# A change to a kernel

A Trainium2 kernel in raw Bass. Each change is traced through the code before it is run; then its result is given, and at the end why.

## The inputs

The reference program's inputs, by name, type and shape:

~~~text
x: float32 [8, 512, 256]
ctx_1024: float32 [8, 512, 256]
mask_Bx1xSxS2_ik1: int32 [8, 1, 512, 512]
mask_Bx1x1xS2_ff0: float32 [8, 1, 1, 512]
L0_xattn_Wv: float32 [256, 256]
L0_xattn_bv: float32 [256]
L0_xattn_Wk: float32 [256, 256]
L0_xattn_bk: float32 [256]
L0_xattn_Wq: float32 [256, 256]
L0_xattn_bq: float32 [256]
L0_xattn_Wo: float32 [256, 256]
L0_xattn_bo: float32 [256]
L0_ffn_W_router: float32 [256, 4]
L0_ffn_W1: float32 [4, 256, 1024]
L0_ffn_b1: float32 [4, 1024]
L0_ffn_Wo: float32 [1024, 256]
L0_ffn_bo: float32 [256]
L0_ffn_ln_gamma: float32 [256]
L0_ffn_ln_beta: float32 [256]
L1_xattn_ln_g: float32 [256]
L1_xattn_ln_b: float32 [256]
L1_xattn_w_in: float32 [1024, 256]
L1_xattn_wp_w1: float32 [128, 256]
L1_xattn_wp_b1: float32 [128]
L1_xattn_wp_ln_g: float32 [128]
L1_xattn_wp_ln_b: float32 [128]
L1_xattn_wp_w2: float32 [3, 128]
L1_xattn_wp_b2: float32 [3]
L1_xattn_w_out: float32 [256, 1024]
L1_xattn_b_out: float32 [256]
L1_ffn_gate_w: float32 [16, 256]
L1_ffn_up_w: float32 [16, 1024, 256]
L1_ffn_up_b: float32 [16, 1024]
L1_ffn_gw: float32 [16, 1024, 256]
L1_ffn_gb: float32 [16, 1024]
L1_ffn_down_w: float32 [16, 256, 1024]
L1_ffn_down_b: float32 [16, 256]
L1_ffn_sh_gate_w: float32 [512, 256]
L1_ffn_sh_up_w: float32 [512, 256]
L1_ffn_sh_down_w: float32 [256, 512]
L2_xattn_Wq: float32 [256, 256]
L2_xattn_bq: float32 [256]
L2_xattn_Wk: float32 [256, 256]
L2_xattn_bk: float32 [256]
L2_xattn_Wv: float32 [256, 256]
L2_xattn_bv: float32 [256]
L2_xattn_Wo: float32 [256, 256]
L2_xattn_bo: float32 [256]
L2_ffn_w1: float32 [256, 1024]
L2_ffn_b1: float32 [1024]
L2_ffn_w2: float32 [1024, 256]
L2_ffn_b2: float32 [256]
L3_xattn_Wq: float32 [256, 256]
L3_xattn_bq: float32 [256]
L3_xattn_Wkv: float32 [256, 512]
L3_xattn_bkv: float32 [512]
L3_xattn_Wp: float32 [256, 256]
L3_xattn_bp: float32 [256]
L3_ffn_Wg: float32 [256, 8]
L3_ffn_We: float32 [8, 256, 256]
L3_ffn_be: float32 [8, 256]
~~~

## The kernel

This version passes the check below. Parts that the changes do not touch are left out, as marked.

~~~python
from contextlib import ExitStack, contextmanager
import concourse.bass as bass
from concourse import mybir
from concourse.alu_op_type import AluOpType as ALU
ACT = mybir.ActivationFunctionType
F32 = mybir.dt.float32
BF16 = mybir.dt.bfloat16
F32R = mybir.dt.float32r
I32 = mybir.dt.int32
U32 = mybir.dt.uint32
AX_X = mybir.AxisListType.X
P = 128
B = 8
S = 512
D = 256
N_TOK = B * S
TB = S // P
NT = N_TOK // P
# ... lines 19 to 23 left out
def batch_loop(nc, count, sems, build_body):
    with nc.Fori(0, count) as b:
        with nc.Block() as block:
            build_body(block, b)
        for s in sems:
            nc.sync.sem_clear(s)
        nc.all_engine_barrier()
@contextmanager
def stage_semaphores(nc, prefix):
    taken = []
    with ExitStack() as held:
# ... lines 35 to 38 left out
        for s in taken:
            nc.sync.sem_clear(s)
        nc.all_engine_barrier()
def chained(eng, sem, base=0):
    count = [0]
    def link(ins):
        count[0] += 1
        ins.then_inc(sem, 1)
        eng.wait_ge(sem, base + count[0])
    link.count = lambda: count[0]
    return link
# ... lines 50 to 59 left out
    sb = lambda n, s, d=F32: ctx.enter_context(nc.sbuf_tensor(prefix + n, s, d))
# ... lines 61 to 75 left out
        last = nc.vector.bn_stats(f.stats[:, t, :], tile_of(t))
    link(last)
    for t in range(TB):
        last = nc.vector.bn_aggr(f.meanvar[:, t, :], f.stats[:, t, :])
    link(last)
    nc.vector.tensor_scalar(f.var[:], f.meanvar[:, :, 1], eps, None, ALU.add).then_inc(f.var_ready, 1)
def ln_apply(nc, dve, link, f, tile_of, done=1):
# ... lines 83 to 96 left out
def load_split(nc, prefix, items):
    MOST = 2048
    with ExitStack() as ctx:
# ... lines 100 to 106 left out
        with nc.Block() as block:
            @block.sync
            def _(sp):
                for n, (src, _, _) in enumerate(items):
# ... lines 111 to 114 left out
            def _(act):
                for n, (_, high, _) in enumerate(items):
# ... lines 117 to 119 left out
            def _(dve):
                for n, (_, high, low) in enumerate(items):
# ... lines 122 to 124 left out
def product(nc, out, pairs, start=True, stop=True, **kw):
    for n, ((wh, wl), (xh, xl)) in enumerate(pairs):
        nc.tensor.matmul(out, wh, xh, start=start and n == 0, stop=False, **kw)
        nc.tensor.matmul(out, wh, xl, start=False, stop=False, **kw)
        last = nc.tensor.matmul(out, wl, xh, start=False, stop=stop and n == len(pairs) - 1, **kw)
    return last
UNROLL = 2
def batches(eng, step):
    with eng.Fori(0, B // UNROLL) as i:
# ... lines 134 to 137 left out
        sb = lambda n, s, d=F32: ctx.enter_context(nc.sbuf_tensor(prefix + n, s, d))
# ... lines 139 to 190 left out
def moe_top2(nc, A, G):
    E = 8
    UNITS = TB * E // 2
    RING = 4
    with ExitStack() as ctx:
        sb = lambda n, s, d=F32: ctx.enter_context(nc.sbuf_tensor("m3_" + n, s, d))
        psum = lambda n, s, d=F32: ctx.enter_context(nc.psum_tensor("m3_" + n, s, d))
# ... lines 198 to 206 left out
        lower = sb("lower", [P, E, E])
# ... lines 208 to 214 left out
        logits_ready, shifted, exp_ready, y_ready, y_used, chain = (
            sem(n) for n in ("logits_ready", "shifted", "exp_ready", "y_ready", "y_used", "chain"))
        CHAINED = 12 + UNITS
# ... lines 218 to 223 left out
        lower_triangle(nc, lower, E, lower_set)
        with ExitStack() as tmp:
            both_parts(nc, tmp, G, "m3_", A["L3_ffn_be"].rearrange("e d -> (e d)"), be2, ones2)
        with nc.Block() as block:
# ... lines 228 to 257 left out
            def _(dve):
# ... lines 259 to 261 left out
                def step(b, u):
                    link = chained(dve, chain, b * CHAINED)
# ... lines 264 to 267 left out
                    nc.vector.tensor_tensor(gate[:], logits, mx[:].unsqueeze(2).to_broadcast([P, TB, E]),
# ... lines 269 to 272 left out
                    link(nc.vector.tensor_tensor(gate[:], ex[:], rz[:].unsqueeze(2).to_broadcast([P, TB, E]), ALU.mult))
                    rank_experts(nc, link, gate, rank, cmp, eq, lower, E)
# ... lines 275 to 277 left out
                    link(nc.vector.tensor_tensor(disp[:], picked[:], rtotal[:].unsqueeze(2).to_broadcast([P, TB, E]), ALU.mult))
# ... lines 279 to 290 left out
                    assert link.count() == CHAINED, link.count()
                batches(dve, step)
def both_parts(nc, ctx, G, prefix, vector, out2, ones2):
    n = vector.shape[0]
    sb = lambda name, s, d=F32: ctx.enter_context(nc.sbuf_tensor(prefix + name, s, d))
# ... lines 296 to 298 left out
    with nc.Block() as block:
# ... lines 300 to 303 left out
        def _(dve):
            link = chained(dve, step)
            link(nc.vector.memset(rest[:], 1.0))
            link(nc.vector.tensor_copy(ones2[:], rest[:, 0:1].to_broadcast([2, ones2.shape[1]])))
# ... lines 308 to 312 left out
def lower_triangle(nc, lower, E, lower_set):
    with nc.Block() as block:
        @block.gpsimd
        def _(pool):
            nc.gpsimd.memset(lower[:], 1.0).then_inc(lower_set, 1)
            pool.wait_ge(lower_set, 1)
            nc.gpsimd.affine_select(out=lower[:], in_=lower[:], compare_op=ALU.is_gt, fill=0.0, base=0,
                                    pattern=[[1, E], [-1, E]], channel_multiplier=0).then_inc(lower_set, 1)
            pool.wait_ge(lower_set, 2)
def rank_experts(nc, link, score, rank, cmp, eq, lower, E):
    for t in range(TB):
        rows = score[:, t, :].unsqueeze(1).to_broadcast([P, E, E])
        cols = score[:, t, :].unsqueeze(2).to_broadcast([P, E, E])
        nc.vector.tensor_tensor(cmp[:, t], rows, cols, ALU.is_gt)
        last = nc.vector.tensor_tensor(eq[:, t], rows, cols, ALU.is_equal)
    link(last)
    for t in range(TB):
        last = nc.vector.tensor_tensor(eq[:, t], eq[:, t], lower[:], ALU.mult)
# ... lines 331 to 333 left out
def moe_top1(nc, A, G):
    E, F = 4, 1024
# ... lines 336 to 338 left out
    with ExitStack() as ctx:
        sb = lambda n, s, d=F32: ctx.enter_context(nc.sbuf_tensor("m0_" + n, s, d))
        psum = lambda n, s, d=F32: ctx.enter_context(nc.psum_tensor("m0_" + n, s, d))
# ... lines 342 to 354 left out
        lower = sb("lower", [P, E, E])
# ... lines 356 to 370 left out
        h_free, parts_free, y_taken, y_stats_done, y_stats_seen, y_var_ready, y_std_ready, chain, tail_chain = (
            sem(n) for n in ("h_free", "parts_free", "y_taken", "y_stats_done", "y_stats_seen", "y_var_ready", "y_std_ready",
                             "chain", "tail_chain"))
        with ExitStack() as tmp:
            b1_whole = tmp.enter_context(nc.sbuf_tensor("m0_b1_whole", [ROWS, F], F32))
            b1_high = tmp.enter_context(nc.sbuf_tensor("m0_b1_high", [ROWS, F], F32R))
            with nc.Block() as block:
# ... lines 378 to 386 left out
                def _(dve):
                    link = chained(dve, chain)
# ... lines 389 to 395 left out
            nc.sync.sem_clear(chain)
            nc.all_engine_barrier()
        lower_triangle(nc, lower, E, consts_set)
        xe_h, xe_l = sb("xe_h", [P, E, KD, S], F32R), sb("xe_l", [P, E, KD, S], F32R)
        with nc.Block() as block:
# ... lines 401 to 416 left out
        CHAINED = 4
        TAIL = 6
        with nc.Block() as block:
            @block.tensor
            def _(pe):
# ... lines 422 to 444 left out
                def step(b, u):
# ... lines 446 to 458 left out
                    def output(m):
# ... lines 460 to 462 left out
                        for t in range(TB):
                            cols = slice(t * P, (t + 1) * P)
                            last = product(nc, psY[:, t, :], [((h_h[:, m % 2, cols], h_l[:, m % 2, cols]),
                                                               (wo_h[:, m, :], wo_l[:, m, :]))], start=(m == 0 and t % 2 == 0),
                                           stop=(m == MF - 1), skip_group_check=True)
# ... lines 468 to 510 left out
            def _(dve):
# ... lines 512 to 518 left out
                def route(n):
# ... lines 520 to 522 left out
                    link = chained(dve, chain, n * CHAINED)
                    rank_experts(nc, link, logits, rank, cmp, eq, lower, E)
                    assert link.count() == CHAINED, link.count()
# ... lines 526 to 540 left out
                def step(b, u):
# ... lines 542 to 561 left out
                    link = chained(dve, tail_chain, b * TAIL)
# ... lines 563 to 583 left out
                    link(nc.vector.tensor_tensor(y[:, u], y[:, u], gamma[:].unsqueeze(1).to_broadcast([P, TB, D]), ALU.mult))
                    tiles = G.X[:, bass.ds(b * TB, TB), :]
                    link(nc.vector.tensor_tensor(tiles, tiles, y[:, u], ALU.add))
                    assert link.count() == TAIL, link.count()
                batches(dve, step)
def pwl_ffn(nc, A, G):
# ... lines 590 to 595 left out
    with ExitStack() as ctx:
        sb = lambda n, s, d=F32: ctx.enter_context(nc.sbuf_tensor("p2_" + n, s, d))
        psum = lambda n, s, d=F32: ctx.enter_context(nc.psum_tensor("p2_" + n, s, d))
# ... lines 599 to 622 left out
        with nc.Block() as block:
# ... lines 624 to 629 left out
        with nc.Block() as block:
            @block.tensor
            def _(pe):
# ... lines 633 to 642 left out
                def step(b, u):
                    for m in range(MF):
# ... lines 645 to 652 left out
                        for t in range(TB):
                            out = psY[:, t, :]
                            if m == 0:
                                nc.tensor.matmul(out, ones2[:, 0:P], b2[:], start=(t % 2 == 0), stop=False, skip_group_check=True)
                            last = nc.tensor.matmul(out, h[:, m % 2, t * P:(t + 1) * P], w2[:, m, :], start=False,
                                                    stop=(m == MF - 1), skip_group_check=True)
# ... lines 659 to 710 left out
            def _(dve):
# ... lines 712 to 729 left out
                def tail(b):
# ... lines 731 to 733 left out
                    tiles = G.X[:, bass.ds(b * TB, TB), :]
# ... lines 735 to 770 left out
def attention_projections(nc, A, G, nm, q_dram, k_dram, v_dram, w, q_scale):
    STORES = 3 * KD * 16
    with ExitStack() as ctx:
        sb = lambda n, s, d=F32: ctx.enter_context(nc.sbuf_tensor(nm + n, s, d))
        psum = lambda n, s, d=F32: ctx.enter_context(nc.psum_tensor(nm + n, s, d))
# ... lines 776 to 795 left out
        with nc.Block() as block:
# ... lines 797 to 811 left out
        def rounds(eng, step):
            with eng.Fori(0, B // 2) as i:
                for u in range(2):
                    step(i * 2 + u, u, i)
        with nc.Block() as block:
            @block.sync
            def _(sp):
                sp.dma_start(cT[:, 0], ctxT[:, :, 0:S]).then_inc(cT_loaded[0], 16)
                def store_parts(third, parts, dram, stored, b, u):
                    sp.wait_ge(third, b + 1)
                    sp.sem_inc(seen, 1)
                    for n in range(3):
                        for k in range(KD):
                            heads = dram[n, bass.ds(b, 1), :, k * P // DH:(k + 1) * P // DH, :]
                            sp.dma_start(heads.rearrange("a d h t -> (a h) d t"), parts[:, u, n, k, :]).then_inc(stored[u], 16)
                def step(b, u, i):
                    sp.wait_ge(cT_low, b + 1)
                    sp.sem_inc(seen, 1)
                    sp.dma_start(cT[:, 1 - u], ctxT[:, :, bass.ds(((b + 1) % B) * S, S)]).then_inc(cT_loaded[1 - u], 16)
                    sp.wait_ge(v_taken, b + 2)
                    sp.sem_inc(seen, 1)
                    sp.dma_start(v_dram[bass.ds(b, 1)].rearrange("a t p c -> p (a t) c"), V[:, u].rearrange("p t h v -> p t (h v)")
# ... lines 834 to 899 left out
            def _(dve):
# ... lines 901 to 909 left out
                def step(b, u, i):
# ... lines 911 to 915 left out
                    nc.vector.tensor_tensor(V[:, u, :, :, 0:DH], psV[:].rearrange("p t (h d) -> p t h d", h=H),
                                            bv[:].rearrange("p (h d) -> p h d", h=H).unsqueeze(1).to_broadcast([P, TB, H, DH]),
# ... lines 918 to 927 left out
def attention(nc, A, G, nm, w, q_scale, hidden=None, added=None):
# ... lines 929 to 934 left out
    with ExitStack() as ctx:
# ... lines 936 to 940 left out
        sb = lambda n, s, d=F32: ctx.enter_context(nc.sbuf_tensor(nm + n, s, d))
        psum = lambda n, s, d=F32: ctx.enter_context(nc.psum_tensor(nm + n, s, d))
# ... lines 943 to 965 left out
        x_full, x_free, oT_ready, bias_added, chain, e0_ready = (
            sem(n) for n in ("x_full", "x_free", "oT_ready", "bias_added", "chain", "e0_ready"))
        turned_out = sem("turned_out")
        mask_loaded, mask_done, pool_chain = sem("mask_loaded"), sem("mask_done"), sem("pool_chain")
        sems = [a_ready, a_used, max_ready, s_ready, exp_done, head_done, pv_done, o_copied, oh_ready, on_ready, x_full,
                x_free, oT_ready, bias_added, chain, e0_ready, turned_out, mask_loaded, mask_done, pool_chain]
        load_weights(nc, [(wo[:], w.Wo.rearrange("(k p) d -> p k d", p=P)), (bo[:], bcast_row(w.bo))], loaded)
        def load_stacks(sp, par, g, count, b):
            heads = slice(g * GH, (g + count) * GH)
            for first, run in RUNS:
                part = Q_PARTS[first]
                for stack, src in ((qs, q_dram[part:part + 1, bass.ds(b, 1), :, heads, :].rearrange("r a d h t -> r (a d) (h t)")
                                    .to_broadcast([run, DH, count * GH * S])),
                                   (ks, k_dram[0:run, bass.ds(b, 1), :, heads, :].rearrange("r a d h t -> r (a d) (h t)"))):
                    sp.dma_start(stack[first * DH:(first + run) * DH, par, heads, :].rearrange("p h t -> p (h t)"), src
                                 ).then_inc(group_loaded[par][g], 16)
            if added is not None:
                src = added_dram[:, bass.ds(b * S, S)].unsqueeze(1).to_broadcast([3, count * GH, S])
                sp.dma_start(ks[mask_row:mask_row + 3, par, heads, :], src).then_inc(group_loaded[par][g], 16)
        def load_values(sp, par, b):
            sp.dma_start(V[:, par].rearrange("p t h v -> p t (h v)"),
                         v_dram[bass.ds(b, 1)].rearrange("a t p c -> p (a t) c")).then_inc(v_loaded[par], 16)
        if added is not None:
            madd, mparts, mrest = sb("madd", [B, S]), sb("mparts", [B, 3, S], BF16), sb("mrest", [B, S])
            with nc.Block() as block:
# ... lines 991 to 998 left out
                def _(dve):
                    link = chained(dve, chain)
                    dve.wait_ge(loaded, 16 * 3)
                    split_parts(nc, link, madd[:], [mparts[:, i, :] for i in range(3)], mrest[:]).then_inc(set_up, 1)
            nc.sync.sem_clear(chain)
            nc.sync.sem_clear(set_up)
            nc.all_engine_barrier()
        if hidden is not None:
            mask, maskT, score = hidden
            m_int = sb("m_int", [P, TB, S], I32)
# ... lines 1009 to 1016 left out
        def load_mask(sp, which, b):
            sp.dma_start(m_int[:], which[bass.ds(b, 1)].rearrange("a p t s -> p (a t) s")).then_inc(mask_loaded, 16)
        def mask_by_query(link, par):
            link(nc.gpsimd.tensor_scalar(hide_q[:, par], m_int[:], 0.0, HIDDEN, ALU.is_equal, ALU.mult))
            return least_maximum(link, par)
        def least_maximum(link, par):
# ... lines 1023 to 1026 left out
            link(nc.gpsimd.tensor_scalar(least[:, par], lower_half[:, :, 0], 0.0, HIDDEN, ALU.is_equal, ALU.mult))
            return nc.gpsimd.tensor_scalar(least[:, par], least[:, par], score, None, ALU.add)
        def mask_by_key(link, par):
            link(nc.gpsimd.tensor_scalar(is_hidden[:], m_int[:], 0.0, None, ALU.is_equal))
# ... lines 1031 to 1044 left out
        def program(block, i, body):
            steps_of_psX = uses_of(body)
            count = {(what, n): k for k, (_, what, n) in enumerate(steps_of_psX)}
# ... lines 1048 to 1054 left out
            def at(step, *whats):
                return [(what, n, k) for k, (s, what, n) in enumerate(steps_of_psX) if s == step and what in whats]
# ... lines 1057 to 1100 left out
            def _(pool):
                link = chained(pool, pool_chain)
# ... lines 1103 to 1115 left out
                for u in range(LONG):
# ... lines 1117 to 1120 left out
                    if hidden is not None:
                        pool.wait_ge(mask_loaded, 16 * (2 * u + 1))
                        pool.wait_ge(x_free, count[("sums", TB * u + TB - 1)] + 1)
# ... lines 1124 to 1131 left out
            def _(pe):
# ... lines 1133 to 1158 left out
                def values(t, kts):
                    u, h = t // H, t % H
                    for kt in kts:
# ... lines 1162 to 1167 left out
                        for q in range(TB):
                            last = nc.tensor.matmul(psO[q * VP:(q + 1) * VP, h % GH, :], V[:, u % PAIR, kt, h, :],
                                                    pT[:, t % 2, kt, q * P:(q + 1) * P], start=(kt == 0), stop=(kt == TB - 1),
                                                    skip_group_check=True)
# ... lines 1172 to 1219 left out
            def _(act):
                for t in range(steps):
# ... lines 1222 to 1248 left out
                    if t % GH == 1 and GH < t <= n_heads + 1:
                        g = t // GH - 1
                        act.wait_ge(pv_done, (g + 1) * GH)
                        if g > 0:
                            act.wait_ge(x_full, count[("heads", g - 1)] + 1)
# ... lines 1254 to 1266 left out
            def _(dve):
                link = chained(dve, chain)
                def split_maxima(n):
                    par, g = a_par(n // NG), n % NG
                    if hidden is not None:
                        link(nc.vector.tensor_tensor(mx[:, par, g], mx[:, par, g], least[:, par].unsqueeze(1).to_broadcast([P, GH, TB]), ALU.max))
                    link(nc.vector.tensor_scalar(nmx[:], mx[:, par, g].rearrange("p j q -> p q j"), -1.0, None, ALU.mult))
                    if n > 0:
                        dve.wait_ge(x_full, count[("max", n - 1)] + 1)
                    split_parts(nc, link, nmx[:], [nparts[:, :, r, :] for r in range(3)], nrest[:]).then_inc(max_ready, 1)
                    dve.wait_ge(max_ready, n + 1)
                def take_output(n, k):
# ... lines 1279 to 1282 left out
                    if hidden is not None:
                        dve.wait_ge(e0_ready, u + 1)
                        weight = e0_of(u)[:, g].unsqueeze(3).to_broadcast([P, GH, TB, VW])
# ... lines 1286 to 1291 left out
                    nc.vector.tensor_tensor(on[:].rearrange("p q (h d) -> p h q d", h=H)[:, heads], oraw[:, :, :, 0:DH],
                                            rden[:].unsqueeze(3).to_broadcast([P, GH, TB, DH]), ALU.mult).then_inc(on_ready, 1)
                def add_out(n, k):
# ... lines 1295 to 1297 left out
                    tiles = G.X[:, bass.ds((first + u) * TB + 2 * r, 2), :]
# ... lines 1299 to 1306 left out
                for t in range(steps):
# ... lines 1308 to 1311 left out
                    if t < n_heads:
# ... lines 1313 to 1316 left out
                        for half in range(2):
# ... lines 1318 to 1322 left out
                            else:
                                for j in range(2):
                                    q = 2 * half + j
                                    last = nc.vector.tensor_tensor_reduce(
                                        out=scored[:, j], in0=psA[:, n % 2, j, :], in1=hide_q[:, par, q, :], scale=1.0, scalar=HIDDEN,
                                        op0=ALU.add, op1=ALU.max, accum_out=mx[:, par, h // GH, h % GH, q:q + 1])
# ... lines 1329 to 1336 left out
        with nc.Block() as block:
            program(block, 0, body=False)
        for s in sems:
            nc.sync.sem_clear(s)
        nc.all_engine_barrier()
        batch_loop(nc, B // LONG, sems, lambda block, i: program(block, i, body=True))
        with nc.Block() as block:
# ... lines 1344 to 1367 left out
LD = 128
# ... lines 1369 to 1372 left out
        sb = lambda n, s, d=F32: ctx.enter_context(nc.sbuf_tensor("l1_" + n, s, d))
# ... lines 1374 to 1386 left out
def cosine_sums(nc, A, G, z_dram, gsum):
    with ExitStack() as ctx:
        sb = lambda n, s, d=F32: ctx.enter_context(nc.sbuf_tensor("l1s_" + n, s, d))
        psum = lambda n, s, d=F32: ctx.enter_context(nc.psum_tensor("l1s_" + n, s, d))
# ... lines 1391 to 1409 left out
        with nc.Block() as block:
# ... lines 1411 to 1416 left out
        def rounds(eng, step):
            with eng.Fori(0, B // 2) as i:
                for u in range(2):
                    step(i * 2 + u, u, i)
        with nc.Block() as block:
            @block.sync
            def _(sp):
                load = lambda b, s: sp.dma_start(cx[:, s], ctx_rows[bass.ds(b, 1)].rearrange("a p t d -> p (a t) d")).then_inc(cx_loaded[s], 16)
                load(0, 0)
                def step(b, u, i):
# ... lines 1427 to 1429 left out
                    for n in range(2):
                        sp.wait_ge(zT_ready[n], b + 2)
                        sp.sem_inc(set_up, 1)
                        sp.dma_start(z_dram[n].rearrange("(k p) t -> p k t", p=P)[:, :, bass.ds(b * S, S)], zT[:, n]).then_inc(z_stored[n], 16)
# ... lines 1434 to 1438 left out
            def _(pe):
                for m in range(KD):
                    nc.tensor.matmul(psG[:, m, 0:P], zeros[:], zeros[:], start=True, stop=False, skip_group_check=True)
                def step(b, u, i):
                    for n, (z, ready) in enumerate(((zk, zk_ready), (zq, zq_ready))):
# ... lines 1444 to 1449 left out
                    for m in range(KD):
                        half = slice(m * P, (m + 1) * P)
                        for out, z, rhs in ((psG[:, m, 0:D], zq, lambda t: zq[:, u, t, :]), (psG[:, m, D:D + 1], zq, lambda t: ones[:]),
                                            (psG[:, m, D + 1:D + 2], zk, lambda t: ones[:])):
                            for t in range(TB):
                                last = nc.tensor.matmul(out, z[:, u, t, half], rhs(t), start=False, stop=False, skip_group_check=True)
# ... lines 1456 to 1473 left out
            def _(pool):
                def step(b, u, i):
                    link = chained(pool, pool_chain, b * 2)
                    for z, x, ready, done in ((zk, nk, nk_ready, zk_ready), (zq, nq, nq_ready, zq_ready)):
                        pool.wait_ge(ready, b + 2)
                        pool.wait_ge(sums_ready, b + 1)
                        g, o = (v[:].unsqueeze(1).to_broadcast([P, TB, D]) for v in (lng, lnb))
# ... lines 1481 to 1484 left out
            def _(dve):
# ... lines 1486 to 1488 left out
                def moments(r, sources, b):
                    for n, source in enumerate(sources):
# ... lines 1491 to 1527 left out
def cosine_weights(nc, A, G, win, gsum, coef, wwh):
    with ExitStack() as ctx:
        sb = lambda n, s, d=F32: ctx.enter_context(nc.sbuf_tensor("l1w_" + n, s, d))
        psum = lambda n, s, d=F32: ctx.enter_context(nc.psum_tensor("l1w_" + n, s, d))
# ... lines 1532 to 1546 left out
        psC = psum("psC", [P, LH, LD])
        psM = psum("psM", [P, S])
        psN = psum("psN", [P, S])
        loaded, step, chain = sem("loaded"), sem("step"), sem("chain")
# ... lines 1551 to 1555 left out
        with nc.Block() as block:
            @block.tensor
            def _(pe):
# ... lines 1559 to 1571 left out
                for h in range(LH):
                    cols = slice(h * LD, (h + 1) * LD)
                    for k in range(KD):
                        last = nc.tensor.matmul(psC[:, h, :], wc[:, k, cols], u[:, k, cols], start=(k == 0), stop=(k == KD - 1))
# ... lines 1576 to 1599 left out
            def _(dve):
                link = chained(dve, chain)
# ... lines 1602 to 1605 left out
                nc.vector.tensor_tensor(wc[:].rearrange("p k (h d) -> p (k h) d", d=LD), w3,
                                        wmean[:].unsqueeze(2).to_broadcast([P, KD * LH, LD]), ALU.subtract).then_inc(to_pe, 1)
# ... lines 1608 to 1614 left out
                link(nc.vector.scalar_tensor_tensor(corr[:], psC[:], 1.0 / N_TOK, offdiag[:].unsqueeze(1).to_broadcast([P, LH, LD]),
# ... lines 1616 to 1646 left out
def cosine_apply(nc, A, G, z_dram, win, wout, bout, coef, wwh):
    KW = LD + 1
    UNITS = 2 * TB
    CHAINED = 11
    with ExitStack() as ctx:
        sb = lambda n, s, d=F32: ctx.enter_context(nc.sbuf_tensor("l1a_" + n, s, d))
        psum = lambda n, s, d=F32: ctx.enter_context(nc.psum_tensor("l1a_" + n, s, d))
# ... lines 1654 to 1670 left out
        f_in_psum, f_taken, stats_done, nsq_ready, norm_ready, rnorm_ready, chain = (
            [sem(n + "_k"), sem(n + "_q")] for n in ("f_in_psum", "f_taken", "stats_done", "nsq_ready", "norm_ready", "rnorm_ready", "chain"))
# ... lines 1673 to 1678 left out
        with nc.Block() as block:
# ... lines 1680 to 1694 left out
        def loop(eng, step):
            with eng.Fori(0, B) as b:
                step(b)
        with nc.Block() as block:
            @block.sync
            def _(sp):
                def load(n, b):
                    sp.dma_start(zT[:, n], z_dram[n].rearrange("(k p) t -> p k t", p=P)[:, :, bass.ds(b * S, S)]).then_inc(z_loaded[n], 16)
# ... lines 1703 to 1716 left out
            def _(pool):
                def step(b):
                    tiles = G.X[:, bass.ds(b * TB, TB), :]
                    nc.gpsimd.tensor_tensor(tiles, tiles, bout[:].unsqueeze(1).to_broadcast([P, TB, D]), ALU.add).then_inc(bias_added, 1)
# ... lines 1721 to 1842 left out
            def _(dve):
# ... lines 1844 to 1848 left out
                def norms(n, f, number):
                    link = chained(dve, chain[n], number * CHAINED)
# ... lines 1851 to 1872 left out
                    assert link.count() == CHAINED, link.count()
                def scaled(n, number):
# ... lines 1875 to 1877 left out
                    for t in range(TB):
                        f = (fk, fq)[n][:, t, :].rearrange("p (h d) -> p h d", h=LH)
                        last = nc.vector.tensor_tensor(f if n else kh[:, t, :, 0:LD], f, rnorm[:, n, t, :].unsqueeze(2).to_broadcast([P, LH, LD]),
# ... lines 1881 to 1893 left out
                def step(b):
# ... lines 1895 to 1913 left out
                    tiles = G.X[:, bass.ds(b * TB, TB), :].rearrange("p (c t) d -> p c (t d)", c=2)
# ... lines 1915 to 1918 left out
CE = 16
CAP = N_TOK // CE * 2
# ... lines 1921 to 1923 left out
SB = 4
def expert_choice(nc, A, G):
    assert CAP == P * SB
# ... lines 1927 to 1937 left out
def shared_expert(nc, A, G, rows_dram, sT_dram, x_dram):
    MF = SHF // P
    with ExitStack() as ctx:
        sb = lambda n, s, d=F32: ctx.enter_context(nc.sbuf_tensor("sh_" + n, s, d))
        psum = lambda n, s, d=F32: ctx.enter_context(nc.psum_tensor("sh_" + n, s, d))
# ... lines 1943 to 1963 left out
        of_batch = lambda dram, b: dram[bass.ds(b, 1)].rearrange("a p t d -> p (a t) d")
        with nc.Block() as block:
            @block.sync
            def _(sp):
# ... lines 1968 to 1971 left out
                def step(b, u):
# ... lines 1973 to 1976 left out
                    sp.dma_start(sT_dram[:, bass.ds(b * S, S)], scoreT[:]).then_inc(scoreT_stored, 16)
                    sp.wait_ge(y_taken, b + 2)
                    sp.dma_start(of_batch(x_b, b), G.X[:, bass.ds(b * TB, TB), :]).then_inc(x_stored, 16)
# ... lines 1980 to 1985 left out
            def _(pe):
                f.tensor_turn(pe, 0, first=True)
                def step(b, u):
                    pe.wait_ge(f.low_ready, b + 1)
                    def output(m):
# ... lines 1991 to 1993 left out
                        for t in range(TB):
                            cols = slice(t * P, (t + 1) * P)
                            last = product(nc, psY[:, t, :], [((h_h[:, m % 2, cols], h_l[:, m % 2, cols]), (wd_h[:, m, :], wd_l[:, m, :]))],
                                           start=(m == 0 and t % 2 == 0), stop=(m == MF - 1), skip_group_check=True)
# ... lines 1998 to 2054 left out
            def _(dve):
# ... lines 2056 to 2060 left out
                def step(b, u):
                    for m in range(MF):
                        n = b * MF + m
                        dve.wait_ge(up_in_psum, n + 1)
                        dve.wait_ge(sg_ready, n + 2)
                        nc.vector.tensor_tensor(h[:, m % 2, :], psU[:, m % 2, :], sg[:, m % 2, :], ALU.mult).then_inc(h_ready, 1)
                        dve.wait_ge(h_high, n + 1)
                        nc.vector.tensor_tensor(h_l[:, m % 2, :], h[:, m % 2, :], h_h[:, m % 2, :].bitcast(F32), ALU.subtract).then_inc(h_low, 1)
                        if m == 0:
                            dve.wait_ge(xn_stored, b * 16 + 16)
                            f.vector_norm(dve, b + 1, b + 1)
                        if m == 2:
                            f.vector_low(dve, b + 1, 1 - u)
                    dve.wait_ge(h_used, (b + 1) * MF + 2)
                    tiles = G.X[:, bass.ds(b * TB, TB), :]
                    nc.vector.tensor_tensor(tiles, tiles, psY[:], ALU.add).then_inc(y_taken, 1)
                batches(dve, step)
# ... lines 2078 to 2097 stand in the diff
        hot_p = sb("hot_p", [P, 2, CE, P], BF16)
        hot_j, numbers = sb("hot_j", [P, NT * CE, SB]), sb("numbers", [P, NT, CE, 2 * SB], BF16)
        zeros = sb("zeros", [P, P], BF16)
        token = sb("token", [P, CE, SB])
        psC, psS, psI = psum("psC", [P, S]), psum("psS", [P, NT, CE]), psum("psI", [P, CE, 2 * SB])
        loaded, iotas, set_up, chain = sem("loaded"), sem("iotas"), sem("set_up"), sem("chain")
        counted, summed = sem("counted"), sem("summed")
        slot_ready, slotT_ready, hot_ready, hot_used, index_ready = (sem(n) for n in ("slot_ready", "slotT_ready", "hot_ready", "hot_used", "index_ready"))
        with nc.Block() as block:
            @block.sync
            def _(sp):
                chunks = sT_dram.rearrange("e (c s) -> c e s", s=S)
                for c in range(CHUNKS):
                    sp.dma_start(s128[c * CE:(c + 1) * CE, :], chunks[c]).then_inc(loaded, 16)
                sp.dma_start(s16[:], sT_dram).then_inc(loaded, 16)
                sp.wait_ge(loaded, 16 * (CHUNKS + 1))
            @block.gpsimd
            def _(pool):
                nc.gpsimd.iota(same_i[:], [[-1, P]], base=P, channel_multiplier=1).then_inc(iotas, 1)
                nc.gpsimd.iota(iota_i[:], [[1, P]], base=0, channel_multiplier=0).then_inc(iotas, 1)
                nc.gpsimd.iota(part_i[:], [[0, 1]], base=0, channel_multiplier=1).then_inc(iotas, 1)
                pool.wait_ge(iotas, 3)
            @block.vector
            def _(dve):
# ... lines 2122 to 2128 stand in the diff
                nc.vector.tensor_copy(iota_p[:], iota_i[:])
                nc.vector.tensor_copy(iota_j[:], iota_i[:, 0:SB])
                nc.vector.tensor_copy(tile_f[:], iota_i[:, 0:NT])
# ... lines 2132 to 2155 stand in the diff
                link = chained(dve, chain)
                t = thr[0:CE, :].bitcast(F32)
                link(nc.vector.tensor_scalar(above[:], s16[:], t, 0.0, ALU.is_gt, ALU.add, accum_out=n_above[:]))
                nc.vector.tensor_scalar(room[:], n_above[:], -1.0, float(CAP), ALU.mult, ALU.add)
                link(nc.vector.tensor_scalar(equal[:], s16[:], t, None, ALU.is_equal))
                link(nc.vector.tensor_tensor_scan(rank[:], equal[:], equal[:], 0.0, ALU.add, ALU.max))
                link(nc.vector.scalar_tensor_tensor(equal[:], rank[:], room[:], equal[:], ALU.is_le, ALU.mult))
                link(nc.vector.tensor_tensor(above[:], above[:], equal[:], ALU.add))
                link(nc.vector.tensor_tensor_scan(rank[:], above[:], above[:], 0.0, ALU.add, ALU.max))
                link(nc.vector.scalar_tensor_tensor(rank[:], rank[:], 2.0 * CAP, above[:], ALU.subtract, ALU.mult))
                nc.vector.tensor_scalar(rank[:], rank[:], 2.0 * CAP - 1.0, None, ALU.add).then_inc(slot_ready, 1)
                dve.wait_ge(slotT_ready, 1)
                link(nc.vector.tensor_copy(slot_i[:], psS[:]))
                link(nc.vector.tensor_scalar(slot[:], slot_i[:], 2, None, ALU.logical_shift_right))
                nc.vector.tensor_copy(slot_p[:], slot[:])
                link(nc.vector.tensor_scalar(slot_i[:], slot_i[:], SB - 1, None, ALU.bitwise_and))
                link(nc.vector.tensor_copy(slot_j[:], slot_i[:]))
                link(nc.vector.tensor_tensor(hot_j[:], slot_j[:].rearrange("p n e -> p (n e)").unsqueeze(2).to_broadcast([P, NT * CE, SB]),
                                             iota_j[:].unsqueeze(1).to_broadcast([P, NT * CE, SB]), ALU.is_equal))
                hot = hot_j[:].rearrange("p (n e) j -> p n e j", e=CE)
                nc.vector.tensor_scalar(numbers[:, :, :, 0:SB], hot, part_f[:], None, ALU.mult)
                link(nc.vector.tensor_tensor(numbers[:, :, :, SB:], hot,
                                             tile_f[:].unsqueeze(2).unsqueeze(3).to_broadcast([P, NT, CE, SB]), ALU.mult))
            @block.tensor
            def _(pe):
                nc.tensor.matmul(psI[:].rearrange("p e j -> p (e j)"), zeros[:], zeros[:], start=True, stop=True)
                pe.wait_ge(slot_ready, 1)
                for c in range(NT):
                    last = nc.tensor.transpose(psS[:, c, :], rank[:, c * P:(c + 1) * P], G.ident[0:CE, 0:CE])
                last.then_inc(slotT_ready, 1)
# ... lines 2186 to 2209 stand in the diff
                nc.vector.tensor_scalar(token[:], psI[:, :, SB:], float(P), None, ALU.mult).then_inc(index_ready, 1)
                dve.wait_ge(index_ready, 1)
                nc.vector.tensor_tensor(index[:], token[:], psI[:, :, 0:SB], ALU.add).then_inc(index_ready, 1)
                dve.wait_ge(index_ready, 2)
def run_experts(nc, A, G, rows_dram, x_dram, index):
    MF = CF // P
    CHUNK = KD * CF // 2
    CHUNKS = 2 * KD + MF * D // CHUNK
    GATHER = 16 * SB
    with ExitStack() as ctx:
        sb = lambda n, s, d=F32: ctx.enter_context(nc.sbuf_tensor("ex_" + n, s, d))
        psum = lambda n, s, d=F32: ctx.enter_context(nc.psum_tensor("ex_" + n, s, d))
        sem = ctx.enter_context(stage_semaphores(nc, "ex_"))
        w_h, w_l = sb("w_h", [P, 2, CHUNKS, CHUNK], F32R), sb("w_l", [P, 2, CHUNKS, CHUNK], F32R)
        whole = G.X[:].rearrange("p n d -> p (n d)")[:, 0:CHUNKS * CHUNK].rearrange("p (c n) -> p c n", c=CHUNKS)
# ... lines 2225 to 2228 left out
        xT_h, xT_l = sb("xT_h", [P, 2, KD, CAP], F32R), sb("xT_l", [P, 2, KD, CAP], F32R)
        weight = sb("weight", [P, SB])
        sg, h = sb("sg", [P, 2, CAP]), sb("h", [P, 2, CAP])
        h_h, h_l = sb("h_h", [P, 2, CAP], F32R), sb("h_l", [P, 2, CAP], F32R)
        y = sb("y", [P, 2, SB, D])
        psT = psum("psT", [P, KD, CAP])
        psU, psG, psY = psum("psU", [P, 2, CAP]), psum("psG", [P, 2, CAP]), psum("psY", [P, SB, D])
# ... lines 2236 to 2246 left out
        def experts(eng, step):
            with eng.Fori(0, CE // 2) as i:
                for u in range(2):
                    step(i * 2 + u, u, i)
        def load_chunk(sp, e, c):
            if c < 2 * KD:
                name, k = ("L1_ffn_gw", "L1_ffn_up_w")[c // KD], c % KD
                src, dst = A[name][bass.ds(e, 1), k * P:(k + 1) * P, :].rearrange("a p f -> p (a f)"), whole[:, c, :]
            else:
                part = MF // 2
                lo = (c - 2 * KD) * part * P
                src = A["L1_ffn_down_w"][bass.ds(e, 1), lo:lo + part * P, :].rearrange("a (m p) d -> p (a m) d", p=P)
                dst = whole[:, c, :].rearrange("p (m d) -> p m d", d=D)
            sp.dma_start(dst, src).then_inc(w_loaded[c], 16)
        def load_bias(sp, e, s):
            src = A["L1_ffn_down_b"][bass.ds(e, 1), :].partition_broadcast(P).rearrange("p a d -> p (a d)")
            sp.dma_start(db[:, s, :], src).then_inc(db_loaded, 16)
        with nc.Block() as block:
# ... lines 2265 to 2284 left out
            def _(pool):
                def get(s):
                    for j in range(SB):
                        nc.gpsimd.indirect_dma_start(out=xg[:, s, j, :], out_offset=None, in_=rows_dram,
                                                     in_offset=bass.IndirectOffsetOnAxis(idx_get[:, s, j:j + 1], 0)).then_inc(gathered[s], 16)
# ... lines 2290 to 2292 left out
                def step(e, u, i):
                    pool.wait_ge(add_ready, e + 1)
                    pool.sem_inc(pool_seen, 1)
                    for j in range(SB):
                        pool.wait_ge(y_ready, e * SB + j + 1)
                        pool.sem_inc(pool_seen, 1)
                        nc.gpsimd.indirect_dma_start(out=x_dram, out_offset=bass.IndirectOffsetOnAxis(idx_add[:, u, j:j + 1], 0),
# ... lines 2300 to 2309 left out
            def _(pe):
# ... lines 2311 to 2328 left out
                def step(e, u, i):
                    for m in range(MF):
# ... lines 2331 to 2342 left out
                        for j in range(SB):
                            last = product(nc, psY[:, j, :], [((h_h[:, m % 2, j * P:(j + 1) * P], h_l[:, m % 2, j * P:(j + 1) * P]),
                                                               (w_h[:, u, c, down], w_l[:, u, c, down]))],
                                           start=(m == 0 and j % 2 == 0), stop=(m == MF - 1), skip_group_check=True)
# ... lines 2347 to 2382 left out
            def _(dve):
# ... lines 2384 to 2409 left out
                def step(e, u, i):
                    for m in range(MF):
# ... lines 2412 to 2418 left out
                        if m == 6:
                            dve.wait_ge(adds_done, e + 1)
                            nc.vector.tensor_copy(idx_add[:, u, :], index[:, bass.ds(e, 1), :].rearrange("p a j -> p (a j)")).then_inc(add_ready, 1)
                            dve.wait_ge(gathered[u], i * GATHER + GATHER)
                            nc.vector.tensor_copy(idx_get[:, u, :], index[:, bass.ds((e + 2) % CE, 1), :].rearrange("p a j -> p (a j)"))
                            nc.vector.tensor_copy(weight[:], xg[:, u, :, bass.ds(e + D, 1)].rearrange("p j a -> p (j a)")).then_inc(weight_ready, 1)
# ... lines 2425 to 2428 left out
                    nc.vector.tensor_tensor(y[:, u], psY[:], db[:, u, :].unsqueeze(1).to_broadcast([P, SB, D]), ALU.add).then_inc(y_taken, 1)
# ... lines 2430 to 2434 left out
def build_program(nc, A, out, stages):
    with ExitStack() as ctx:
        sb = lambda n, s, d=F32: ctx.enter_context(nc.sbuf_tensor(n, s, d))
        sem = lambda n: ctx.enter_context(nc.semaphore(n))
        G = Shared()
        G.X = sb("X", [P, NT, D])
# ... lines 2441 to 2446 left out
        with nc.Block() as block:
# ... lines 2448 to 2462 left out
        with nc.Block() as block:
# ... lines 2464 to 2499 left out
~~~

## The check

Each version is built for the chip and then run in the instruction-level simulator with its race detector on. The run must end, and the outputs must be finite and agree with the reference within bounds. A version can fail by a data race, a semaphore race, a deadlock, NaN or inf, wrong values, a read of memory that it has not written, or a refusal by the build. The simulator fills memory that was never written with NaN and refuses most reads of bytes that still belong to an earlier tile.

## Change 1, to the kernel above

~~~diff
--- before.py
+++ after.py
@@ -2078,20 +2078,20 @@
 def choose_tokens(nc, A, G, sT_dram, index):
     CHUNKS = P // CE
     BITS = 30
-    PASS = 2
     with ExitStack() as ctx:
         sb = lambda n, s, d=F32: ctx.enter_context(nc.sbuf_tensor("ch_" + n, s, d))
         psum = lambda n, s, d=F32: ctx.enter_context(nc.psum_tensor("ch_" + n, s, d))
         sem = ctx.enter_context(stage_semaphores(nc, "ch_"))
-        s128, reached = sb("s128", [P, S]), sb("reached", [P, S])
+        s128, reached = sb("s128", [P, S]), sb("reached", [P, 3, S], BF16)
         same_i, same = sb("same_i", [P, P], I32), sb("same", [P, P])
-        thr, bit, cand, keep = (sb(n, [P, 1], I32) for n in ("thr", "bit", "cand", "keep"))
-        count = sb("count", [P, 1])
+        thr = sb("thr", [P, 1], I32)
+        tries, bits, cand, keep = (sb(n, [P, 4], I32) for n in ("tries", "bits", "cand", "keep"))
+        count = sb("count", [P, 4])
         s16, above, equal, rank = (sb(n, [CE, N_TOK]) for n in ("s16", "above", "equal", "rank"))
         n_above, room = sb("n_above", [CE, 1]), sb("room", [CE, 1])
         slot = sb("slot", [P, NT, CE], I32)
         slot_i = sb("slot_i", [P, NT, CE], I32)
-        slot_p, slot_j = sb("slot_p", [P, NT, CE], BF16), sb("slot_j", [P, NT, CE], BF16)
+        slot_p, slot_j = sb("slot_p", [P, NT, CE]), sb("slot_j", [P, NT, CE], BF16)
         iota_i, iota_p, iota_j = sb("iota_i", [P, P], I32), sb("iota_p", [P, P], BF16), sb("iota_j", [P, SB], BF16)
         part_i, part_f = sb("part_i", [P, 1], I32), sb("part_f", [P, 1])
         tile_f = sb("tile_f", [P, NT])
@@ -2122,7 +2122,10 @@
                 link = chained(dve, chain)
                 nc.vector.memset(thr[:], 0)
                 nc.vector.memset(zeros[:], 0.0)
-                nc.vector.memset(bit[:], 1 << (BITS - 1))
+                upper, lower = 1 << (BITS - 1), 1 << (BITS - 2)
+                for n, (tried, brought) in enumerate(((lower, lower), (upper | lower, lower), (upper, lower), (upper, upper))):
+                    nc.vector.memset(tries[:, n:n + 1], tried)
+                    nc.vector.memset(bits[:, n:n + 1], brought)
                 dve.wait_ge(iotas, 3)
                 link(nc.vector.tensor_scalar(same_i[:], same_i[:], CE - 1, None, ALU.bitwise_and))
                 link(nc.vector.tensor_scalar(same[:], same_i[:], 0.0, None, ALU.is_equal))
@@ -2132,24 +2135,32 @@
                 link(nc.vector.tensor_copy(part_f[:], part_i[:]))
         nc.sync.sem_clear(chain)
         nc.all_engine_barrier()
-        def bit_body(block, i):
+        CHAINED = 5
+        with nc.Block() as block:
             @block.vector
             def _(dve):
-                link = chained(dve, chain)
-                for n in range(PASS):
-                    link(nc.vector.tensor_tensor(cand[:], thr[:], bit[:], ALU.bitwise_or))
-                    nc.vector.tensor_scalar(reached[:], s128[:], cand[:].bitcast(F32), 0.0, ALU.is_ge, ALU.add,
-                                            accum_out=count[:]).then_inc(counted, 1)
-                    dve.wait_ge(summed, n + 1)
-                    link(nc.vector.scalar_tensor_tensor(keep[:], psC[:, 0:1], float(CAP), bit[:], ALU.is_ge, ALU.mult))
-                    nc.vector.tensor_tensor(thr[:], thr[:], keep[:], ALU.bitwise_or)
-                    link(nc.vector.tensor_scalar(bit[:], bit[:], 1, None, ALU.logical_shift_right))
+                with dve.Fori(0, BITS // 2) as i:
+                    link = chained(dve, chain, i * CHAINED)
+                    link(nc.vector.tensor_tensor(cand[:], tries[:], thr[:].to_broadcast([P, 4]), ALU.bitwise_or))
+                    for n in range(3):
+                        last = nc.vector.tensor_scalar(reached[:, n], s128[:], cand[:, n:n + 1].bitcast(F32), 0.0, ALU.is_ge, ALU.add,
+                                                       accum_out=count[:, n:n + 1])
+                    last.then_inc(counted, 1)
+                    dve.wait_ge(summed, i + 1)
+                    link(nc.vector.scalar_tensor_tensor(keep[:], psC[:, 0:4], float(CAP), bits[:], ALU.is_ge, ALU.mult))
+                    nc.vector.tensor_scalar(bits[:], bits[:], 2, None, ALU.logical_shift_right)
+                    link(nc.vector.tensor_tensor(keep[:, 0:2], keep[:, 0:2], keep[:, 2:4], ALU.bitwise_xor))
+                    link(nc.vector.tensor_tensor(keep[:, 0:1], keep[:, 0:1], keep[:, 1:2], ALU.bitwise_xor))
+                    nc.vector.tensor_tensor(thr[:], thr[:], keep[:, 0:1], ALU.bitwise_or)
+                    link(nc.vector.tensor_scalar(tries[:], tries[:], 2, None, ALU.logical_shift_right))
             @block.tensor
             def _(pe):
-                for n in range(PASS):
-                    pe.wait_ge(counted, n + 1)
-                    nc.tensor.matmul(psC[:, 0:1], same[:], count[:], start=True, stop=True).then_inc(summed, 1)
-        batch_loop(nc, BITS // PASS, [chain, counted, summed], bit_body)
+                with pe.Fori(0, BITS // 2) as i:
+                    pe.wait_ge(counted, i + 1)
+                    nc.tensor.matmul(psC[:, 0:3], same[:], count[:, 0:3], start=True, stop=True)
+                    nc.tensor.matmul(psC[:, 3:4], same[:], count[:, 2:3], start=True, stop=True).then_inc(summed, 1)
+        nc.sync.sem_clear(chain)
+        nc.all_engine_barrier()
         with nc.Block() as block:
             @block.vector
             def _(dve):
@@ -2186,24 +2197,26 @@
         nc.sync.sem_clear(chain)
         nc.all_engine_barrier()
         ROUND = 4
-        def place_body(block, i):
+        with nc.Block() as block:
             @block.vector
             def _(dve):
-                for n in range(ROUND):
-                    if n >= 2:
-                        dve.wait_ge(hot_used, n - 1)
-                    where = slot_p[:, bass.ds(i * ROUND + n, 1), :].rearrange("p a e -> p (a e)").unsqueeze(2).to_broadcast([P, CE, P])
-                    nc.vector.tensor_tensor(hot_p[:, n % 2], where, iota_p[:].unsqueeze(1).to_broadcast([P, CE, P]),
-                                            ALU.is_equal).then_inc(hot_ready, 1)
+                dve.sem_inc(hot_used, 2)
+                with dve.Fori(0, NT // ROUND) as i:
+                    for n in range(ROUND):
+                        dve.wait_ge(hot_used, i * ROUND + n + 1)
+                        for e in range(CE):
+                            where = slot_p[:, bass.ds(i * ROUND + n, 1), e:e + 1].rearrange("p a e -> p (a e)")
+                            last = nc.vector.tensor_scalar(hot_p[:, n % 2, e], iota_p[:], where, None, ALU.is_equal)
+                        last.then_inc(hot_ready, 1)
             @block.tensor
             def _(pe):
-                for n in range(ROUND):
-                    pe.wait_ge(hot_ready, n + 1)
-                    for e in range(CE):
-                        last = nc.tensor.matmul(psI[:, e, :], hot_p[:, n % 2, e, :], numbers[:, i * ROUND + n, e, :],
-                                                start=False, stop=False, skip_group_check=True)
-                    last.then_inc(hot_used, 1)
-        batch_loop(nc, NT // ROUND, [hot_ready, hot_used], place_body)
+                with pe.Fori(0, NT // ROUND) as i:
+                    for n in range(ROUND):
+                        pe.wait_ge(hot_ready, i * ROUND + n + 1)
+                        for e in range(CE):
+                            last = nc.tensor.matmul(psI[:, e, :], hot_p[:, n % 2, e, :], numbers[:, i * ROUND + n, e, :],
+                                                    start=False, stop=False, skip_group_check=True)
+                        last.then_inc(hot_used, 1)
         with nc.Block() as block:
             @block.vector
             def _(dve):
~~~

### Trace

1. The diff, in order.
- Declarations: `PASS` goes. `reached` becomes [P, 3, S] BF16, `tries, bits, cand, keep` are [P, 4] I32, `count` is [P, 4] F32, and `slot_p` becomes F32.
- Set-up: the memset of `bit` becomes eight memsets of columns of `tries` and `bits`.
- Bit search: `batch_loop` of 15 trips with two bits in sequence becomes one Block with a `Fori` of 15 on each engine. It touches `chain`, `counted`, `summed`, `psC[:, 0:4]` and `thr`.
- Placing: `batch_loop` of 8 becomes one Block with `Fori` loops. `hot_p` is written by 16 `tensor_scalar` per tile, and `hot_used` is primed by 2.

2. Space. `reached` goes from 2048 to 3072 bytes per partition, `slot_p` from 1024 to 2048, and the small tiles add some tens of bytes. Growth is about 2 KiB. The printed large tiles are `G.X` at 32 KiB, four 16 KiB tiles, and `hot_p`, `numbers` and `hot_j` at 8 KiB each, far from 208 KiB; tiles on left-out lines are not in that sum.

3. Set-up values. `upper` is 2^29 and `lower` is 2^28. Columns of `tries` are 2^28, 3·2^28, 2^29, 2^29; columns of `bits` are 2^28, 2^28, 2^28, 2^29. All are exact in fp32, so the fp32 ALU that the Trainium skill describes for VectorE loses nothing. All four columns are written, and the later links in that block come after them on the same engine. No read of unwritten bytes here.

4. Does the search still compute the same threshold? Call the four keeps k0 to k3: `lower` if count(thr|lower) ≥ 512, `lower` if count(thr|upper|lower) ≥ 512, `lower` if count(thr|upper) ≥ 512, `upper` on the same count. The two XORs give k0^k2^k1^k3.
If `upper` passes, the smaller candidate thr|lower passes as well, k0 and k2 cancel, and the result is `upper` plus k1. If it fails, k1, k2 and k3 are 0 and k0 remains. Both are the greedy two-bit answer. Trip 0 decides bits 29 and 28, trip 7 bits 15 and 14, trip 14 bits 1 and 0. Shifts by 2 of `tries` and `bits` keep the columns in step. The final shift to 0 is unused.

5. DVE order within a trip. `link` wraps cand, the keep product, the first XOR, the second XOR and the `tries` shift: 5, equal to `CHAINED`. Trip 0 waits 1 to 5, trip 7 waits 36 to 40, trip 14 waits 71 to 75. `chain` is cleared and followed by `nc.all_engine_barrier()` before the Block.
- `cand` is read by three instructions as scalar only after its link.
- `keep` is linked before the first XOR, with the `bits` shift between the keep product and it; the `bits` shift itself follows the wait on the product that reads `bits`.
- `thr` is written after the second XOR's link. The `tries` shift follows it on the FIFO queue and carries a link, so next trip's cand read of `thr` comes after a later instruction's completion.
Every same-engine read-after-write has a wait, which the DRAIN warning of the Trainium skill's VectorE page asks for.

6. DVE against PE. Trip i: `last.then_inc(counted, 1)` stands on the third count instruction; the queue is strict FIFO, so the first two accumulator outputs precede it. PE waits `counted` ≥ i+1, and the second matmul increments `summed`; matmuls complete in program order by the Trainium skill's TensorE page, so both outputs stand. DVE waits `summed` ≥ i+1 before reading `psC`. `count` is rewritten next trip only after that wait, and PE overwrites `psC` in trip i+1 only after `counted` i+2, which follows the keep product's link. Last values are 15 and 15. No race and no cycle.

7. Two `start=True` matmuls in one bank: does the second spoil columns 0 to 2? The Trainium skill's PSUM page says `first_mm` clears bits over the bank, not data. Neither result is accumulated later, and the first group has `stop=True`. Columns 0:3 and 3:4 cover the [P, 4] read. Column 3 takes `count[:, 2:3]`, so `count`'s unwritten column 3 is never read: the first matmul names `count[:, 0:3]`. No NaN arises.

8. Operands. `reached[:, n]` is BF16 in SBUF holding 0 or 1, while the accumulator goes to F32 `count`. Counts per partition reach 512, exact in fp32; the skill gives VectorE compute as FP32 internal, and the BF16 output does not feed the sum. `thr[:].to_broadcast([P, 4])` widens a [P, 1] view. The keep product has one PSUM input and one SBUF input, so the one-PSUM-input rule holds.

9. Placing: semaphore values. `dve.sem_inc(hot_used, 2)` makes 2. Tile k waits `hot_used` ≥ k+1. k = 0 and 1 pass at 1 and 2; k = 2 needs 3, one PE completion, so tile 0 has been read before slot 0 is rewritten. k = 16 needs 17, 15 completions, tiles 0 to 14, and its slot was last read by tile 14. k = 31 needs 32, 30 completions, tiles 0 to 29, and its slot was tile 29's. PE waits `hot_ready` 1 to 32. Could the prime and PE's increments stand in for each other? PE cannot increment before `hot_ready` 1, which DVE issues after its prime and first wait, so the sum at each wait is determined.

10. Writes of one tile: 16 instructions write `hot_p[:, n % 2, e]`, disjoint, with the increment on the last. `where` is [P, 1, 1] flattened to [P, 1]. `slot_p` is now F32 and is written by `nc.vector.tensor_copy(slot_p[:], slot[:])`, with later linked instructions behind it in that block. `iota_p` 0 to 127 is exact in BF16, and a partition number below 128 matches in fp32; larger numbers match none, as intended for unchosen tokens.

11. The pointer scalar has a register-held offset, `bass.ds(i * ROUND + n, 1)`. Is this legal? The Trainium skill permits a [P, 1] scalar at its own dtype but does not say whether its address may come from a register. The printed code has register offsets on tensor and matmul operands only. This remains a small build risk.

12. The end of the placing Block. DVE's last wait covers tiles 0 to 29, and the next Block reads `psI` with no wait on `hot_used`. Does the Block exit cover tiles 30 and 31? In the earlier form, PE's last increments of `hot_used` in a trip were also unwaited, and `nc.sync.sem_clear(s)` followed the Block at once. That clear would have conflicted with an increment still in flight unless leaving the Block orders completion. The lost explicit barrier is therefore probably redundant, though the Block's implementation is not printed.
`counted`, `summed`, `hot_ready` and `hot_used` are no longer cleared per trip, but their counts now rise with i, and `stage_semaphores` stands around the stage.

13. Weighing. The arithmetic, link counts, PSUM bits and slot reuse close. The riskiest new access is the read of `psI` after the placing Block, closed by the ordering that the earlier `sem_clear` after a Block already relied on; second is the register-addressed scalar. The forecast is a pass, with a build refusal as the main remaining doubt.

Verdict before the run: it passes the check (chance of passing: 80 in 100).

### Result

The version passed the check.

## Why change 1 passed

A near version failed with a data race:

~~~text
RaceCondition: Single-core race (core 0)
WRITE(ch_reached) without proper synchronization with prior op WRITE(ch_reached) which is DVE instruction #4084, but this WRITE is only synchronized with DVE instructions through #4083.
[cut]
~~~

From that version to this one:

~~~diff
--- before.py
+++ after.py
@@ -2083,5 +2083,5 @@
         psum = lambda n, s, d=F32: ctx.enter_context(nc.psum_tensor("ch_" + n, s, d))
         sem = ctx.enter_context(stage_semaphores(nc, "ch_"))
-        s128, reached = sb("s128", [P, S]), sb("reached", [P, S])
+        s128, reached = sb("s128", [P, S]), sb("reached", [P, 3, S], BF16)
         same_i, same = sb("same_i", [P, P], I32), sb("same", [P, P])
         thr = sb("thr", [P, 1], I32)
@@ -2144,5 +2144,5 @@
                     link(nc.vector.tensor_tensor(cand[:], tries[:], thr[:].to_broadcast([P, 4]), ALU.bitwise_or))
                     for n in range(3):
-                        last = nc.vector.tensor_scalar(reached[:], s128[:], cand[:, n:n + 1].bitcast(F32), 0.0, ALU.is_ge, ALU.add,
+                        last = nc.vector.tensor_scalar(reached[:, n], s128[:], cand[:, n:n + 1].bitcast(F32), 0.0, ALU.is_ge, ALU.add,
                                                        accum_out=count[:, n:n + 1])
                     last.then_inc(counted, 1)
~~~

The easiest place to break was the count loop. Three `tensor_scalar` instructions run back to back on VectorE with no wait among them, and only the last carries `last.then_inc(counted, 1)`. Each has a full-size output that nothing reads, besides its `accum_out`.

In the near version all three wrote `reached[:]`, the same bytes. Its message names a `WRITE(ch_reached)` against a prior `WRITE(ch_reached)` by DVE instruction #4084, while the later write is synchronized only through #4083. The likely pair is two neighbouring trips of `for n in range(3)`. The rule comes from the message: a second write to the same bytes on VectorE needs a wait that covers the first, or an explicit drain, even when the data is scrap.

Here `nc.vector.tensor_scalar(reached[:, n], ...` gives each trip its own slice of `[P, 3, S]`, and `accum_out=count[:, n:n + 1]` its own column, so the three overlap nowhere. The next `Fori` trip rewrites all three only after `dve.wait_ge(summed, i + 1)`, which PE reaches after `counted`, and after the later links.

In the earlier kernel one `reached` sufficed because each write was followed by `dve.wait_ge(summed, n + 1)` before the next.

On a chip. No chip run of this version is shown, and a pass in the simulator leaves that open.

The trace in hindsight. The forecast was right, but the trace did not test the access that the near version broke. Step 5 checks `chain`, `cand`, `keep` and `thr`, step 6 checks `count` and `psC`, and step 8 looks at `reached[:, n]` only for dtype and the sum; no step asks whether the three unwaited writes overlap.

Step 5 holds in "Every same-engine read-after-write has a wait": `thr`'s write has no increment of its own, but the wait on the following `tries` shift stands before the next trip's read, as the step says.

Step 13 ranks the `psI` read and the register-addressed scalar as riskiest. The pass settles both for the checker: the build took the scalar, and no race was reported at `psI`. Step 12 rested on the unprinted Block implementation, as it said.

To carry over. When one waited instruction becomes several unwaited ones on the same engine, check that every output is disjoint, including a scrap output that exists only beside an `accum_out`.
